# A change to a kernel

A Trainium2 kernel in raw Bass. Each change is traced through the code before it is run; then its result is given, and at the end why.

## The inputs

From the reference program:

~~~python
kernel_name = 'mk_adaln_d2_jaxref_r8_28c836'
~~~

The reference program's inputs, by name, type and shape:

~~~text
L0_attn_x: float32 [8, 256, 128]
L0_attn_w_qkv: float32 [384, 128]
L0_attn_w_gated: float32 [128, 128]
L0_attn_w_proj: float32 [128, 128]
L0_attn_gn_weight: float32 [128]
L0_attn_gn_bias: float32 [128]
L0_ffn_Wg: float32 [128, 8]
L0_ffn_W1: float32 [8, 128, 512]
L0_ffn_b1: float32 [8, 512]
L0_ffn_W2: float32 [8, 512, 128]
L0_ffn_b2: float32 [8, 128]
L0_c: float32 [8, 128]
L0_wmod: float32 [128, 768]
L1_attn_Wq: float32 [128, 128]
L1_attn_Wk: float32 [128, 128]
L1_attn_Wv: float32 [128, 128]
L1_attn_Wo: float32 [128, 128]
L1_ffn_router_w: float32 [8, 128]
L1_ffn_router_b: float32 [8]
L1_ffn_gate_w: float32 [8, 512, 128]
L1_ffn_up_w: float32 [8, 512, 128]
L1_ffn_down_w: float32 [8, 128, 512]
L1_c: float32 [8, 128]
L1_wmod: float32 [128, 768]
~~~

## The kernel

This version passes the check below. Parts that the changes do not touch are left out, as marked.

~~~python
from contextlib import ExitStack
from itertools import zip_longest
import numpy as np
import concourse.bass as bass
from concourse import mybir
F32 = mybir.dt.float32
BF16 = mybir.dt.bfloat16
I32 = mybir.dt.int32
U32 = mybir.dt.uint32
ALU = mybir.AluOpType
ACT = mybir.ActivationFunctionType
AX_X = mybir.AxisListType.X
P = 128
NB, T, C = 8, 256, 128
H, HD = 16, 8
E, F = 8, 512
TOK = NB * T
NT = TOK // P
KT = T // P
FK = F // P
CHOICES = 2
TILES = (CHOICES * TOK + E * (P - 1)) // P
RING = 4
EPS = 1e-5
FLOOR = 0.25
BIG = 3.0e38
PARTS = 3
HALF_ROWS = 64
MAX_ROW = 48
HH = H // 2
SLOTS = 12
MAX_LATE = 3
LAST_LOADS = 4
LANES = 4
STACKS = 4
TWO_ONES = float(np.array([0x3F803F80], np.uint32).view(np.float32)[0])
CONST_COLS = [("ident", P), ("causal", P), ("same_head", P),
# ... lines 38 to 43 left out
CONST_N = _o
D_MAJOR = np.arange(C).reshape(H, HD).T.reshape(-1)
# ... lines 46 to 79 left out
def rows_by_output(w):
    return w.reshape(2, 2, 4, HD, C).transpose(0, 2, 1, 3, 4).reshape(C, C)
def uses_of(r):
    return (TILES - r + RING - 1) // RING
LAYER0_TOTAL = {
    **dict.fromkeys(("x_t_ps", "h_t", "v_ps", "x_mid", "out_ps", "w_out", "o_t", "h_mul",
                     "h2_ps", "h2_t", "logits_ps", "logits", "qk_ps", "var", "rstd",
                     "mix3_", "mixed_x", "v_"), NB),
    **dict.fromkeys(("stats", "mv", "xh", "h_tok", "mix1_", "mixed"), 2 * NB),
# ... lines 89 to 105 left out
        for base in (name[:at], name[:at - 1]):
# ... lines 107 to 116 left out
def at_least(eng, sem, count, base=0):
    if count > 0:
        eng.wait_ge(sem, count + base)
def cnt(b):
    return max(0, min(b + 1, NB))
def adaln_layers(nc, ins, out):
    ctx = ExitStack()
    with ctx:
        def sb(name, shape, dt=F32):
            return ctx.enter_context(nc.sbuf_tensor(name, [P] + shape, dt))
        def dram(name, shape, dt=F32):
            return nc.dram_tensor(name, shape, dt, kind="Internal").ap()
        handle = Named(lambda name: ctx.enter_context(nc.semaphore(name)))
        sem = Named(lambda name: handle["%s%s" % split_layer(name)[::2]])
        base = Named(lambda name: LAYER0_TOTAL[split_layer(name)[0]] * split_layer(name)[1]
                     if split_layer(name)[0] in LAYER0_TOTAL else 0)
        X = sb("X", [NT, C])
# ... lines 134 to 171 left out
        V = sb("V", [2, KT, 8 * 48])
# ... lines 173 to 188 left out
        den_inv = sb("den_inv", [4, 8])
        logits = sb("logits", [E, NT])
        r_max = sb("r_max", [NT])
        r_min = sb("r_min", [NT])
# ... lines 193 to 265 left out
        bank = [ctx.enter_context(nc.psum_tensor(f"bank{i}", [P, 512], F32)) for i in range(4)]
        pair = [ctx.enter_context(nc.psum_tensor(f"pair{i}", [P, 1024], F32)) for i in range(2)]
        P0, P1, P2, Y0 = bank
        HIDDEN = P1[:, :], P2[:, :]
        UP = Y0[:, :], pair[0][:, 0:512]
        Y_ROWS = pair[0][:, 512:512 + C], pair[1][:, 0:C]
# ... lines 272 to 282 left out
        def is_diagonal(g):
            return g % 3 != 1
# ... lines 285 to 288 left out
        LAG = {0: dict(scores=1, back=2, route=3, last=4, logits=4), 1: dict(max_rows=2, mods=3, back=4, logits=5, last=5)}
        def stages(l, s):
            got = {"front": s, "next": s + 1} | {k: s - v for k, v in LAG[l].items()}
            return {k: (b if 0 <= b < NB else None) for k, b in got.items()}
        def group_at(s, g, lead):
            k = SLOTS * s + g - lead
            return divmod(k, SLOTS) if 0 <= k < NB * SLOTS else (None, None)
        EXP_LEAD = SLOTS + MAX_LATE + SLOTS + SLOTS // 2
        MAX_LEAD = SLOTS + MAX_LATE
        STEPS = {l: range(-1, NB + LAG[l]["last"]) for l in range(2)}
        @block.sync
        def _(sp):
# ... lines 301 to 382 left out
            for s in STEPS[1]:
                b = stages(1, s)
                if b["mods"] is not None:
                    load_mod(1, b["mods"])
                if b["logits"] is not None:
                    store_h(1, b["logits"])
                if b["front"] is not None:
                    store_parts(1, b["front"])
                    load_stacks(1, b["front"])
            load_gb(1)
            ov = out.rearrange("b (k p) c -> p b k c", p=P)
# ... lines 394 to 405 left out
        def _(pe):
# ... lines 407 to 429 left out
            def project_v(l, b, ps):
                for k in range(KT):
                    i = pe.matmul(ps[:, k * P:(k + 1) * P], h_t[:, b % 2, k * P:(k + 1) * P], w_v[:, :],
                                  start=True, stop=True)
                if l == 0:
                    i = pe.matmul(ps[:, T:2 * T], w_gate[:, :], h_t[:, b % 2], start=True, stop=True)
                i.then_inc(sem[f"v_ps{l}"], 1)
# ... lines 437 to 480 left out
            def average_heads(b):
# ... lines 482 to 484 left out
                pe.matmul(P2[:, 0:2], const("head_avg"), gn_mv[:, :], start=True, stop=True).then_inc(sem["gn_avg_ps"], 1)
            def project_out(l, b):
                pe.wait_ge(sem[f"o_t{l}"], base[f"o_t{l}"] + b + 1)
                pe.wait_ge(sem[f"w_out{l}"], base[f"w_out{l}"] + b + 1)
                for k in range(KT):
                    i = pe.matmul(P1[:, k * P:(k + 1) * P], o_t[:, b % 2, k * P:(k + 1) * P], w_out[:, b % 2, :],
                                  start=True, stop=True)
                i.then_inc(sem[f"out_ps{l}"], 1)
            def transpose_h2(l, b):
                pe.wait_ge(sem[f"h_tok{l}"], base[f"h_tok{l}"] + 2 * (b + 1))
                for k in range(KT):
                    i = pe.transpose(P0[:, k * P:(k + 1) * P], h_tok[:, b % 2, k], const("ident"))
                i.then_inc(sem[f"h2_ps{l}"], 1)
# ... lines 498 to 512 left out
            for s in STEPS[0]:
                b = stages(0, s)
                a, m, z, y = b["front"], b["scores"], b["back"], b["route"]
                if a is not None:
                    at_least(pe, sem["rot_a"], cnt(s - 1))
# ... lines 518 to 550 left out
                if z is not None:
                    at_least(pe, sem["rot_b"], cnt(s))
                    at_least(pe, sem["k_tok"], cnt(s - 1))
                    project_out(0, z)
                if m is not None:
                    retention_pv(m, 2)
# ... lines 557 to 582 left out
            def expert_tiles(l):
                def transpose_rows(n, r, uses):
                    pe.wait_ge(sem[f"gathered{r}_{l}"], base[f"gathered{r}_{l}"] + 16 * (uses + 1))
                    pe.transpose(P0[:, 0:P], x_rows[:, r, :], const("ident")).then_inc(sem[f"x_t_e_ps{l}"], 1)
                def first(n, r):
                    pe.wait_ge(sem[f"x_t{l}"], base[f"x_t{l}"] + n + 1)
                    pe.wait_ge(sem[f"w_now{l}"], base[f"w_now{l}"] + 2 * n + 2)
                    if l == 0:
                        at_least(pe, sem["act_hid0"], n - 1)
                    at_least(pe, sem[f"hid_t{l}"], n - 1, base[f"hid_t{l}"])
                    for which, (banks, done) in enumerate(((HIDDEN, f"hidden_ps{l}"), (UP, "up_ps"))[:l + 1]):
                        for k in range(FK):
                            at = banks if l == 1 or k < FK // 2 else UP
                            i = pe.matmul(at[r % 2][:, k * P:(k + 1) * P], w_now[:, r % 2, which, k * P:(k + 1) * P],
                                          x_t[:, r % 2, :], start=True, stop=True)
                        i.then_inc(sem[done], 1)
                def second(n, r):
                    at_least(pe, sem[f"y_rows{l}"], n - 1, base[f"y_rows{l}"])
                    pe.wait_ge(sem[f"w2_now{l}"], base[f"w2_now{l}"] + (n + 1) * (2 - l))
                    if l == 0:
                        pe.wait_ge(sem["act_hid0"], n + 1)
                    pe.wait_ge(sem[f"hid_t{l}"], base[f"hid_t{l}"] + n + 1)
                    for k in range(FK):
                        i = pe.matmul(Y_ROWS[r % 2], hid_t[:, r % 2, k * P:(k + 1) * P], w2_now[:, r % 2, k, :],
                                      start=(k == 0), stop=(k == FK - 1))
                    i.then_inc(sem[f"y_ps{l}"], 1)
                def step(n, r, uses):
                    first(n, r)
                    if exists(n + 1):
                        transpose_rows(n + 1, (r + 1) % RING, uses + (r + 1) // RING)
                    if exists(n - 1):
                        second(n - 1, (r - 1) % RING)
                transpose_rows(0, 0, 0)
                all_tiles(step)
                second(TILES - 1, (TILES - 1) % RING)
# ... lines 618 to 663 left out
                    at_least(pe, sem["softmax_y"], b - 1)
# ... lines 665 to 667 left out
                    out = 2 * t0 + a * P
                    i = pe.matmul(bank[32 * n:32 * n + 32, out:out + P], v_packed[b % 4][:, s0 // P, at:at + 32],
                                  probs[:, g % 4, n * P:(n + 1) * P], start=(g == 0), stop=(g == SLOTS - 1),
                                  skip_group_check=True)
                i.then_inc(sem["pv_1"], 1)
            def max_to_rows(b):
                pe.wait_ge(sem["max_parts"], 2 * (b + 1))
                for k in range(KT):
                    i = pe.transpose(P0[0:2 * H, k * 64:(k + 1) * 64].bitcast(BF16), max_parts[:, b % 2, k], ident_b[:, :])
                i.then_inc(sem["max_t_ps"], 1)
            def output_by_token(b):
                pe.wait_ge(sem["softmax_y"], b + 1)
                for k in range(4):
                    i = pe.transpose(P1[:, k * P:(k + 1) * P], y_keep[:, b % 2, k * P:(k + 1) * P], const("ident"))
                i.then_inc(sem["y_tok_ps"], 1)
            def output_by_channel(b):
                pe.wait_ge(sem["y_tok"], b + 1)
                for k in range(KT):
                    i = pe.transpose(P1[:, k * P:(k + 1) * P], y_tok[:, k, :], const("ident"))
                i.then_inc(sem["o_t_ps"], 1)
            for s in STEPS[1]:
                b = stages(1, s)
                a, mx, z, y = b["front"], b["max_rows"], b["back"], b["logits"]
                for g in range(SLOTS):
                    w, i = group_at(s, g, EXP_LEAD - 1)
                    m, j = group_at(s, g, MAX_LEAD - 1)
                    for _ in zip_longest(exp_scores(w, i) if w is not None else (), max_scores(m, j) if m is not None else ()):
                        pass
                    if m is not None:
                        max_mask(m, j)
                    w, i = group_at(s, g, EXP_LEAD + 2)
                    if w is not None:
                        softmax_pv(w, i)
                    if g == 0 and a is not None:
                        at_least(pe, sem["max_t"], cnt(s - 3))
                        at_least(pe, sem["logits1"], cnt(s - 6), base["logits1"])
                        transpose_x(1, a)
                    if g == 1 and a is not None:
                        project_qk(1, a)
                    if g == 1 and z is not None:
                        at_least(pe, sem["v_1"], cnt(s - 1), base["v_1"])
                        output_by_token(z)
                    if g == 4 and mx is not None:
                        at_least(pe, sem["part1_1"], cnt(s), base["part1_1"])
                        at_least(pe, sem["rest1_1"], cnt(s), base["rest1_1"])
                        at_least(pe, sem["logits1"], cnt(s - 6), base["logits1"])
                        max_to_rows(mx)
                    if g == 4 and z is not None:
                        output_by_channel(z)
                    if g == 6 and z is not None:
                        project_out(1, z)
                    if g == 7 and y is not None:
                        at_least(pe, sem["part1_1"], cnt(s), base["part1_1"])
                        at_least(pe, sem["rest1_1"], cnt(s), base["rest1_1"])
                        at_least(pe, sem["max_t"], cnt(s - 2))
                        at_least(pe, sem["logits1"], cnt(s - 6), base["logits1"])
                        transpose_h2(1, y)
                    if g == 8 and a is not None:
                        at_least(pe, sem["x_mid1"], cnt(s - 4), base["x_mid1"])
                        project_v(1, a, P1)
                    if g == 9 and y is not None:
                        route_logits(1, y)
            routing(1)
            expert_tiles(1)
        @block.vector
        def _(ve):
            def norm_stats(l, which, b):
                tag = f"{l}_{which}"
                for k in range(KT):
                    ve.bn_stats(stats[:, which, k], X[:, b * KT + k, :]).then_inc(sem[f"stats{tag}"], 1)
                ve.wait_ge(sem[f"stats{tag}"], base[f"stats{tag}"] + 2 * (b + 1))
                for k in range(KT):
                    ve.bn_aggr(mv[:, which, k], stats[:, which, k]).then_inc(sem[f"mv{tag}"], 1)
                ve.wait_ge(sem[f"mv{tag}"], base[f"mv{tag}"] + 2 * (b + 1))
                ve.tensor_scalar(var_eps[:, which, :], mv[:, which, :, 1], EPS, None, ALU.add).then_inc(sem[f"var{tag}"], 1)
            def norm_apply(l, which, b):
                tag = f"{l}_{which}"
                ve.wait_ge(sem[f"rstd{tag}"], base[f"rstd{tag}"] + b + 1)
                if which == 0:
                    at_least(ve, sem[f"x_t_ps{l}"], cnt(b - 2), base[f"x_t_ps{l}"])
                else:
                    at_least(ve, sem[f"h_mul{l}"], cnt(b - 2), base[f"h_mul{l}"])
                for k in range(KT):
                    ve.tensor_scalar(xh[:, which, b % 2, k], X[:, b * KT + k, :], mv[:, which, k, 0:1], rstd[:, which, k:k + 1],
                                     ALU.subtract, ALU.mult).then_inc(sem[f"xh{tag}"], 1)
            def read_logits(l, b):
                ve.wait_ge(sem[f"logits_ps{l}"], base[f"logits_ps{l}"] + b + 1)
                dst = logits[:, :, b * KT:(b + 1) * KT].rearrange("p e k -> p k e")
                src = (P2, P0)[l][:, 0:KT * E].rearrange("p (k e) -> p k e", e=E)
                if l == 0:
                    ve.tensor_copy(dst, src).then_inc(sem[f"logits{l}"], 1)
                else:
                    ve.tensor_tensor(dst, src, router_b[:, :].unsqueeze(1).broadcast_to((P, KT, E)), ALU.add)\
                      .then_inc(sem[f"logits{l}"], 1)
            def add_to_x(l, b):
                ve.wait_ge(sem[f"out_ps{l}"], base[f"out_ps{l}"] + b + 1)
                xs = X[:, b * KT:(b + 1) * KT, :]
                ve.tensor_tensor(xs, P1[:, 0:T].rearrange("p (k c) -> p k c", k=KT), xs, ALU.add)\
                  .then_inc(sem[f"x_mid{l}"], 1)
# ... lines 767 to 820 left out
            norm_stats(0, 0, 0)
            norm_apply(0, 0, 0)
            ve.wait_ge(sem["mod_t_ps"], 1)
            kinds = lambda t: t.rearrange("p l (n k) b -> p l n k b", k=3)
# ... lines 825 to 838 left out
            for s in STEPS[0]:
                b = stages(0, s)
                a, m, z, y = b["front"], b["scores"], b["back"], b["route"]
                if b["logits"] is not None:
                    read_logits(0, b["logits"])
                if z is not None:
                    group_stats(z)
                if m is not None:
                    mask_scores(m, 0)
                if y is not None:
                    norm_apply(0, 1, y)
                if m is not None:
                    mask_scores(m, 1)
# ... lines 852 to 855 left out
                if z is not None:
                    group_apply(z)
                n = b["next"]
                if n is not None and n > 0:
                    if n == 1:
# ... lines 861 to 865 left out
                if n is not None and n > 0:
                    norm_apply(0, 0, n)
                if m is not None:
                    mask_scores(m, 3)
# ... lines 870 to 874 left out
            def routing(l):
# ... lines 876 to 882 left out
                L = logits[:, :, :]
                ve.wait_ge(sem[f"logits{l}"], base[f"logits{l}"] + NB)
                if l == 0:
                    ve.wait_ge(sem["bf16_consts"], 5)
# ... lines 887 to 959 left out
            def expert_tiles(l):
                def copy_second(n, r):
                    e = ve.value_load(tile_exp[0:1, bass.ds(n, 1)], min_val=0, max_val=E - 1)
                    ve.tensor_copy(w2_now[:, r % 2], W2[:, bass.ds(e, 1), :, :].rearrange("p e k c -> p (e k) c"))\
                      .then_inc(sem[f"w2_now{l}"], 1)
                    if l == 0:
                        ve.tensor_copy(b2_now[:, r % 2, :], B2[:, bass.ds(e, 1), :]).then_inc(sem["w2_now0"], 1)
                def keep_rows(n, r, uses):
                    if l == 0:
                        ve.wait_ge(sem["w2_now0"], 2 * n + 2)
                    at_least(ve, sem[(f"tile_out{r}", f"scattered{r}_1")[l]], 16 * uses)
                    ve.wait_ge(sem[f"y_ps{l}"], base[f"y_ps{l}"] + n + 1)
                    if l == 0:
                        ve.tensor_tensor(y_rows[:, r, :], Y_ROWS[r % 2], b2_now[:, r % 2, :], ALU.add).then_inc(sem["y_rows0"], 1)
                    else:
                        ve.tensor_copy(y_rows[:, r, :], Y_ROWS[r % 2]).then_inc(sem["y_rows1"], 1)
                def step(n, r, uses):
                    at_least(ve, sem[f"y_ps{l}"], n - 1, base[f"y_ps{l}"])
                    if l == 0:
                        ve.wait_ge(sem["w_now0"], 2 * n + 2)
                        ve.wait_ge(sem["hidden_ps0"], n + 1)
                        for k in range(FK // 2):
                            i = ve.tensor_scalar(hid_t[:, r % 2, k * P:(k + 1) * P], HIDDEN[r % 2][:, k * P:(k + 1) * P],
                                                 b_now[:, r, k:k + 1], 0.0, ALU.add, ALU.max)
                        i.then_inc(sem["hid_t0"], 1)
                    else:
                        ve.wait_ge(sem["act_hid1"], base["act_hid1"] + n + 1)
                        ve.wait_ge(sem["up_ps"], n + 1)
                        ve.tensor_tensor(hid_t[:, r % 2, :], UP[r % 2], hid_g[:, r % 2, :], ALU.mult).then_inc(sem["hid_t1"], 1)
                    if exists(n - 1):
                        keep_rows(n - 1, (r - 1) % RING, uses - (r == 0))
                    if l == 0:
                        at_least(ve, sem["y_rows0"], n)
                    if exists(n + 1):
                        copy_second(n + 1, r + 1)
                ve.wait_ge(sem[f"tile_exp{l}"], base[f"tile_exp{l}"] + 1)
                ve.wait_ge(sem[f"experts{l}_in"], 16 * (2 * E + 2 * (l == 0)))
                copy_second(0, 0)
                all_tiles(step)
                keep_rows(TILES - 1, (TILES - 1) % RING, (TILES - 1) // RING)
            def mix(l, b):
                for k in range(KT):
                    ve.wait_ge(sem[f"mix1_{l}"], base[f"mix1_{l}"] + 2 * b + k + 1)
                    at_least(ve, sem[f"mix3_{l}"], b, base[f"mix3_{l}"])
                    ve.scalar_tensor_tensor(out=y_mix2[:, k, :], in0=y_pair[:, b % 2, 1, k],
                                            scalar=weight[:, 1, b * KT + k:b * KT + k + 1], in1=y_mix[:, k, :],
                                            op0=ALU.mult, op1=ALU.add).then_inc(sem[f"mixed{l}"], 1)
            def mix_into_x(l, b):
                ve.wait_ge(sem[f"mix3_{l}"], base[f"mix3_{l}"] + b + 1)
                xs = X[:, b * KT:(b + 1) * KT, :]
                ve.tensor_tensor(xs, xs, y_mix3[:, :, :], ALU.add).then_inc(sem[f"mixed_x{l}"], 1)
            routing(0)
            expert_tiles(0)
            def max_of(b, g):
                ve.wait_ge(sem["scores_max"], SLOTS * b + g + 1)
                if g == 0:
                    at_least(ve, sem["max_parts"], 2 * b)
                ps = pair[0][:, (g % 2) * 512:(g % 2 + 1) * 512]
                a, i = divmod(g, SLOTS // 2)
                if i < 2:
                    ve.tensor_reduce(row_max[:, 0, HH * a + 4 * i:HH * a + 4 * i + 4], ps.rearrange("p (h s) -> p h s", h=4),
                                     AX_X, ALU.max).then_inc(sem["maxed"], 1)
                else:
                    at = HH * a + 2 * (i - 2)
                    ve.tensor_reduce(row_max[:, 1, at:at + 2], ps.rearrange("p (h s) -> p h s", h=2), AX_X, ALU.max)\
                      .then_inc(sem["maxed"], 1)
            def split_max(b):
                ve.wait_ge(sem["maxed"], SLOTS * (b + 1))
                at_least(ve, sem["max_t_ps"], cnt(b - 2))
                hi, lo = (max_parts[:, b % 2].rearrange("p k (h r) -> p r k h", r=2)[:, r] for r in range(2))
                ve.tensor_scalar(hi, row_max[:, :, :], -1.0, None, ALU.mult).then_inc(sem["max_hi"], 1)
                ve.wait_ge(sem["max_hi"], b + 1)
                ve.scalar_tensor_tensor(out=lo, in0=row_max[:, :, :], scalar=-1.0, in1=hi, op0=ALU.mult, op1=ALU.subtract)\
                  .then_inc(sem["max_parts"], 2)
            def rest_of_qk(b):
                ve.wait_ge(sem["part1_1"], base["part1_1"] + b + 1)
                at_least(ve, sem["part3_1"], cnt(b - 2), base["part3_1"])
                ve.tensor_tensor(rest[:, b % 2, :], P0[:, :], parts[:, b % 2, 0, :], ALU.subtract).then_inc(sem["rest1_1"], 1)
            def divide(b):
                ve.wait_ge(sem["y_tok_ps"], b + 1)
                by_head = P1[:, :].rearrange("p (r x) -> p r x", x=16)
                ve.reciprocal(den_inv[:, :, :].rearrange("p k r -> p (k r)"), by_head[:, :, HD]).then_inc(sem["den_inv"], 1)
                ve.wait_ge(sem["den_inv"], b + 1)
                at_least(ve, sem["o_t_ps"], b)
                ve.tensor_tensor(y_tok[:, :, :].rearrange("p k c -> p (k c)").rearrange("p (r x) -> p r x", x=HD), by_head[:, :, 0:HD],
                                 den_inv[:, :, :].rearrange("p k r -> p (k r)").unsqueeze(2).broadcast_to((P, 32, HD)), ALU.mult)\
                  .then_inc(sem["y_tok"], 1)
            for s in STEPS[1]:
                b = stages(1, s)
                a, z, y, n = b["front"], b["back"], b["logits"], b["next"]
                if s == -1:
                    mix(0, 0)
                    mix_into_x(0, 0)
                    ve.wait_ge(sem["mixed_x0"], 1)
                    norm_stats(1, 0, 0)
                    mix(0, 1)
                    norm_apply(1, 0, 0)
                    mix_into_x(0, 1)
                for g in range(SLOTS):
                    m, i = group_at(s, g, MAX_LEAD)
                    if m is not None:
                        max_of(m, i)
                        if i == SLOTS - 1:
                            split_max(m)
                    if g == 0 and n is not None and n > 0:
                        ve.wait_ge(sem["mixed_x0"], n + 1)
                        norm_stats(1, 0, n)
                    if g == 2 and a is not None:
                        rest_of_qk(a)
                    if g == 2 and z is not None:
                        divide(z)
                    if g == 5 and n is not None and n > 0:
                        norm_apply(1, 0, n)
                    if g == 9 and 0 <= s and s + 2 < NB:
                        mix(0, s + 2)
                    if g == 7 and z is not None:
                        add_to_x(1, z)
                        ve.wait_ge(sem["x_mid1"], base["x_mid1"] + z + 1)
                        norm_stats(1, 1, z)
                    if g == 9 and z is not None:
                        norm_apply(1, 1, z)
                    if g == 10 and y is not None:
                        read_logits(1, y)
                    if g == 11 and 0 <= s and s + 2 < NB:
                        mix_into_x(0, s + 2)
            routing(1)
            expert_tiles(1)
            for b in range(NB + 2):
                if b < NB:
                    for k in range(KT):
                        i = b * KT + k
                        ve.wait_ge(sem["mix1_1"], base["mix1_1"] + i + 1)
                        ve.scalar_tensor_tensor(out=last_mix2[:, i, :], in0=last_pair[:, 1, i, :], scalar=weight[:, 1, i:i + 1],
                                                in1=last_mix1[:, i, :], op0=ALU.mult, op1=ALU.add).then_inc(sem["mixed1"], 1)
                if b >= 2:
                    xs = slice((b - 2) * KT, (b - 1) * KT)
                    ve.wait_ge(sem["mix3_1"], base["mix3_1"] + b - 1)
                    ve.tensor_tensor(X[:, xs, :], X[:, xs, :], last_mix3[:, xs, :], ALU.add).then_inc(sem["mixed_x1"], 1)
        @block.scalar
        def _(act):
            def modulate(l, b):
                act.wait_ge(sem[f"x_t_ps{l}"], base[f"x_t_ps{l}"] + b + 1)
                at_least(act, sem[f"v_ps{l}"], cnt(b - 2), base[f"v_ps{l}"])
                if b == 0 and l == 0:
                    act.wait_ge(sem["mod_t"], 8)
                act.activation(h_t[:, b % 2], P0[:, 0:T], ACT.Identity, bias=mod_t[:, l, 0, b:b + 1],
                               scale=mod_t[:, l, 1, b:b + 1]).then_inc(sem[f"h_t{l}"], 1)
            def split_heads(b):
                act.wait_ge(sem["qk0"], b + 1)
                at_least(act, sem["scores0"], 4 * cnt(b - 2))
                for j in range(4):
                    i = act.activation(q_heads[b % 2][:, j, :], qk[:, b % 3, 0:T], ACT.Copy, scale=const("quad")[:, j:j + 1])
                i.then_inc(sem["q_heads"], 1)
            def first_part(l, b):
                at_least(act, sem[f"parts_out{l}_{b % 2}"], 16 * (b // 2), base[f"parts_out{l}_{b % 2}"])
                act.wait_ge(sem["qk_ps1"], base["qk_ps1"] + b + 1)
                act.copy(parts[:, b % 2, 0, :], P0[:, :]).then_inc(sem["part1_1"], 1)
            def second_part(l, b):
                act.wait_ge(sem[f"rest1_{l}"], base[f"rest1_{l}"] + b + 1)
                act.copy(parts[:, b % 2, 1, :], rest[:, b % 2, :]).then_inc(sem[f"part2_{l}"], 1)
            def keep_h2(l, b):
                act.wait_ge(sem[f"h2_ps{l}"], base[f"h2_ps{l}"] + b + 1)
                at_least(act, sem[f"logits_ps{l}"], b, base[f"logits_ps{l}"])
                act.copy(h2_t[:, :], P0[:, 0:T]).then_inc(sem[f"h2_t{l}"], 1)
            for l in range(2):
                act.dma_start(c_t[:, l, :], ins[f"c_t{l}"]).then_inc(sem["c_in"], 16)
# ... lines 1126 to 1135 left out
            for s in STEPS[0]:
                b = stages(0, s)
                a, m, z, y = b["front"], b["scores"], b["back"], b["route"]
                if a is not None:
                    modulate(0, a)
# ... lines 1141 to 1176 left out
            def expert_tiles(l):
                def keep_x_t(n, r):
                    act.wait_ge(sem[f"x_t_e_ps{l}"], base[f"x_t_e_ps{l}"] + n + 1)
                    act.copy(x_t[:, r % 2, :], P0[:, 0:P]).then_inc(sem[f"x_t{l}"], 1)
                def copy_first(n, r, e):
                    if l == 0:
                        act.copy(b_now[:, r, :], B1[:, bass.ds(e, 1), :].rearrange("p e k -> p (e k)")).then_inc(sem["w_now0"], 1)
                        act.copy(w_now[:, r % 2, 0, :], W1[:, bass.ds(e, 1), :].rearrange("p e f -> p (e f)"))\
                           .then_inc(sem["w_now0"], 1)
                    else:
                        act.copy(w_now[:, r % 2, 0, :], W1[:, bass.ds(e, 1), :].rearrange("p e f -> p (e f)"))\
                           .then_inc(sem["w_now1"], 1)
                        act.copy(w_now[:, r % 2, 1, :], W_up[:, bass.ds(e, 1), :].rearrange("p e f -> p (e f)"))\
                           .then_inc(sem["w_now1"], 1)
                def expert_of(n):
                    return act.value_load(tile_exp[0:1, bass.ds(n, 1)], min_val=0, max_val=E - 1)
                def step(n, r, uses):
                    e = expert_of(n + 2) if exists(n + 2) else None
                    if l == 0:
                        act.wait_ge(sem["w_now0"], 2 * n + 2)
                        act.wait_ge(sem["hidden_ps0"], n + 1)
                        at_least(act, sem["y_ps0"], n - 1)
                        for k in range(FK // 2, FK):
                            i = act.activation(hid_t[:, r % 2, k * P:(k + 1) * P], UP[r % 2][:, k * P:(k + 1) * P],
                                               ACT.Relu, bias=b_now[:, r, k:k + 1])
                        i.then_inc(sem["act_hid0"], 1)
                    else:
                        at_least(act, sem["hid_t1"], n - 1, base["hid_t1"])
                        act.wait_ge(sem["hidden_ps1"], base["hidden_ps1"] + n + 1)
                        act.activation(hid_g[:, r % 2, :], HIDDEN[r % 2], ACT.Silu).then_inc(sem["act_hid1"], 1)
                    if exists(n + 1):
                        keep_x_t(n + 1, r + 1)
                    if exists(n + 2):
                        copy_first(n + 2, (r + 2) % RING, e)
                act.wait_ge(sem[f"tile_exp{l}"], base[f"tile_exp{l}"] + 1)
                act.wait_ge(sem[f"experts{l}_in"], 16 * (2 * E + 2 * (l == 0)))
                if l == 1:
                    act.wait_ge(sem["up_in"], 16 * E)
                for n in range(2):
                    copy_first(n, n, expert_of(n))
                    if n == 0:
                        keep_x_t(0, 0)
                all_tiles(step)
            def gap_exp_of(l):
                act.wait_ge(sem[f"gap{l}"], base[f"gap{l}"] + 1)
                act.activation(gap_exp[:, :], gap[:, :], ACT.Exp).then_inc(sem[f"gap_exp{l}"], 1)
            def mix1(l, b):
                act.wait_ge(sem[f"pair_in{l}_{b % 2}"], base[f"pair_in{l}_{b % 2}"] + 64 * (b // 2 + 1))
                act.wait_ge(sem[f"weights{l}"], base[f"weights{l}"] + 1)
                for k in range(KT):
                    at_least(act, sem[f"mixed{l}"], 2 * (b - 1) + k + 1, base[f"mixed{l}"])
                    act.activation(y_mix[:, k, :], y_pair[:, b % 2, 0, k], ACT.Copy, scale=weight[:, 0, b * KT + k:b * KT + k + 1])\
                       .then_inc(sem[f"mix1_{l}"], 1)
            act.wait_ge(sem["scores0"], 4 * NB)
            b2 = ins["b2"].rearrange("(a e) c -> a (e c)", a=1)
            act.dma_start(B2[:, :, :].rearrange("p e c -> p (e c)"), b2.broadcast_to((P, E * C))).then_inc(sem["experts0_in"], 16)
            gap_exp_of(0)
            expert_tiles(0)
            act.wait_ge(sem["y_ps0"], TILES)
            act.wait_ge(sem["w_now0"], 2 * TILES)
            act.wait_ge(sem["w2_now0"], 2 * TILES)
            for s in STEPS[1]:
                b = stages(1, s)
                a, z, mx, y = b["front"], b["back"], b["max_rows"], b["logits"]
                def keep_v():
                    act.wait_ge(sem["v_ps1"], base["v_ps1"] + a + 1)
                    if a == 0:
                        act.wait_ge(sem["v_ones"], 8)
                    at_least(act, sem["pv_1"], SLOTS * cnt(a - 4), base["pv_1"])
                    to = v_packed[a % 4].rearrange("p k (q x) -> p (k q) x", q=8)
                    got = P1[:, 0:T].rearrange("p (k a j n d) -> p (k a) n j d", k=KT, a=2, j=2, n=4)
                    for j in range(2):
                        i = act.copy(to[:, :, 32 * j:32 * j + HD].rearrange("p (m n) d -> p m n d", n=4), got[:, :, :, j])
                    i.then_inc(sem["v_1"], 1)
                def stack_max(b):
                    act.wait_ge(sem["max_t"], b + 1)
                    at_least(act, sem["scores_exp"], SLOTS * cnt(b - STACKS))
                    for a in range(2):
                        rows = slice(a * HALF_ROWS + MAX_ROW, (a + 1) * HALF_ROWS)
                        act.dma_start(q_half[rows, b % STACKS, :].rearrange("p (h t) -> p h t", h=HH),
                                     max_t[a * H:(a + 1) * H, b % 2, :].unsqueeze(1).broadcast_to((H, HH, T)))\
                          .then_inc(sem[f"max_in{b % 2}"], 16)
                if s == -1:
                    mix1(0, 0)
                    mix1(0, 1)
                if 0 <= s - 1 < E:
                    load_expert(1, s - 1)
                for g in range(SLOTS):
                    w, i = group_at(s, g, EXP_LEAD)
                    if w is not None:
                        act.wait_ge(sem["scores_exp"], SLOTS * w + i + 1)
                        at_least(act, sem["pv_1"], SLOTS * w + i - 3, base["pv_1"])
                        act.activation(probs[:, i % 4, :], half_bank(i), ACT.Exp, scale=float(HD) ** -0.5)\
                           .then_inc(sem["exped"], 1)
                    if g == 0 and a is not None:
                        modulate(1, a)
                    if g == 0 and z is not None:
                        act.wait_ge(sem["pv_1"], base["pv_1"] + SLOTS * (z + 1))
                        at_least(act, sem["y_tok_ps"], cnt(z - 2))
                        act.copy(y_keep[:, z % 2, :], (Y0, P2)[z % 2][:, :]).then_inc(sem["softmax_y"], 1)
                    if g == 2 and a is not None:
                        first_part(1, a)
                    if g == 3 and a is not None:
                        second_part(1, a)
                    if g == 4 and mx is not None:
                        act.wait_ge(sem["max_t_ps"], mx + 1)
                        at_least(act, sem[f"max_in{mx % 2}"], 32 * (mx // 2))
                        act.copy(max_t[0:2 * H, mx % 2, :], P0[0:2 * H, 0:P].bitcast(BF16)).then_inc(sem["max_t"], 1)
                    if g == 5 and mx is not None:
                        stack_max(mx)
                    if g == 5 and z is not None:
                        act.wait_ge(sem["o_t_ps"], z + 1)
                        at_least(act, sem["out_ps1"], cnt(z - 2), base["out_ps1"])
                        act.copy(o_t[:, z % 2, :], P1[:, 0:T]).then_inc(sem["o_t1"], 1)
                    if g == 7 and 0 <= s and s + 2 < NB:
                        mix1(0, s + 2)
                    if g == 8 and y is not None:
                        keep_h2(1, y)
                    if g == 9 and a is not None:
                        keep_v()
            gap_exp_of(1)
            expert_tiles(1)
            act.wait_ge(sem["weights1"], base["weights1"] + 1)
            for i in range(NT):
                if i % (NT // LAST_LOADS) == 0:
                    act.wait_ge(sem[f"last_in{i // (NT // LAST_LOADS)}"], 32)
                act.activation(last_mix1[:, i, :], last_pair[:, 0, i, :], ACT.Copy, scale=weight[:, 0, i:i + 1])\
                   .then_inc(sem["mix1_1"], 1)
        @block.gpsimd
        def _(gp):
            def inverse_root(l, which, b):
                gp.wait_ge(sem[f"var{l}_{which}"], base[f"var{l}_{which}"] + b + 1)
                gp.tensor_tensor(rstd[:, which, :], var_eps[:, which, :], half_neg[:, :], ALU.pow)\
                  .then_inc(sem[f"rstd{l}_{which}"], 1)
            def modulate_rows(l, b):
                gp.wait_ge(sem[f"xh{l}_1"], base[f"xh{l}_1"] + 2 * (b + 1))
                gp.wait_ge(sem[f"mod_bc{b % 4}_{l}"], base[f"mod_bc{b % 4}_{l}"] + 16 * (b // 4 + 1))
                wide = lambda k: mod_bc[:, b % 4, k * C:(k + 1) * C].unsqueeze(1).broadcast_to((P, KT, C))
                at_least(gp, sem[f"h_stored{l}_{b % 2}"], 16 * (b // 2), base[f"h_stored{l}_{b % 2}"])
                at_least(gp, sem[f"h2_ps{l}"], cnt(b - 2), base[f"h2_ps{l}"])
                gp.tensor_tensor(h_tmp[:, :, :], xh[:, 1, b % 2], wide(2), ALU.mult).then_inc(sem[f"h_mul{l}"], 1)
                gp.wait_ge(sem[f"h_mul{l}"], base[f"h_mul{l}"] + b + 1)
                gp.tensor_tensor(h_tok[:, b % 2], h_tmp[:, :, :], wide(1), ALU.add).then_inc(sem[f"h_tok{l}"], 2)
            def scale_w_out(l, b):
                if b == 0 and l == 0:
                    gp.wait_ge(sem["late_in"], 16 * 5)
                if b == 0 and l == 1:
                    gp.wait_ge(sem["w1_in"], 48)
                gp.wait_ge(sem[f"mod_bc{b % 4}_{l}"], base[f"mod_bc{b % 4}_{l}"] + 16 * (b // 4 + 1))
                at_least(gp, sem[f"out_ps{l}"], cnt(b - 2), base[f"out_ps{l}"])
                gp.tensor_tensor(w_out[:, b % 2, :], w_proj[:, :], mod_bc[:, b % 4, 0:C], ALU.mult).then_inc(sem[f"w_out{l}"], 1)
            def third_part(l, b):
                gp.wait_ge(sem[f"part2_{l}"], base[f"part2_{l}"] + b + 1)
                gp.tensor_tensor(parts[:, b % 2, 2, :], rest[:, b % 2, :], parts[:, b % 2, 1, :], ALU.subtract)\
                  .then_inc(sem[f"part3_{l}"], 1)
            gp.wait_ge(sem["first_memsets"], 3)
            inverse_root(0, 0, 0)
            for r in range(4):
                gp.memset(v_wide[r][:, :, :], 0.0).then_inc(sem["v_clear"], 1)
            gp.memset(ones_b[:, :], 1.0).then_inc(sem["bf16_consts"], 1)
            gp.wait_ge(sem["consts_in"], 16)
            for dst, name in ((before_b, "before"), (iota_b, "iota"), (ident_b, "ident"), (tile_id_b, "tile_id")):
# ... lines 1339 to 1343 left out
            for s in STEPS[0]:
                b = stages(0, s)
                a, m, z, y, n = b["front"], b["scores"], b["back"], b["route"], b["next"]
                if z is not None:
                    scale_w_out(0, z)
# ... lines 1349 to 1360 left out
                if n is not None and n > 0:
                    inverse_root(0, 0, n)
                if y is not None:
                    modulate_rows(0, y)
                if z is not None:
                    inverse_root(0, 1, z)
            def expert_tiles(l):
                def gather(n):
                    at_least(gp, sem[f"x_t_e_ps{l}"], n - RING + 1, base[f"x_t_e_ps{l}"])
                    gp.indirect_dma_start(out=x_rows[:, n % RING, :], out_offset=None, in_=h_d[l],
                                          in_offset=bass.IndirectOffsetOnAxis(ap=src_row[:, n:n + 1], axis=0))\
                      .then_inc(sem[f"gathered{n % RING}_{l}"], 16)
                def scatter(n):
                    gp.wait_ge(sem[f"y_rows{l}"], base[f"y_rows{l}"] + n + 1)
                    gp.indirect_dma_start(out=ye_d[l], out_offset=bass.IndirectOffsetOnAxis(ap=dst_row[:, n:n + 1], axis=0),
                                          in_=y_rows[:, n % RING, :], in_offset=None)\
                      .then_inc(sem[f"scattered{n % RING}_{l}"], 16)
                gp.wait_ge(sem[f"gap{l}"], base[f"gap{l}"] + 4)
                gp.tensor_tensor(hot_vals[:, :, 1, :], hot_tile[:, :, :],
                                 tile_id_b[:, :].unsqueeze(2).broadcast_to((P, CHOICES * NT, TILES)), ALU.mult)\
                  .then_inc(sem[f"hot_vals{l}"], 1)
                gp.wait_ge(sem[f"src_row{l}"], base[f"src_row{l}"] + 1)
                for r in range(2):
                    gp.wait_ge(sem[f"h_stored{l}_{r}"], base[f"h_stored{l}_{r}"] + 16 * (NB // 2))
                for n in range(RING):
                    gather(n)
                if l == 1:
                    gp.wait_ge(sem["dst_row1"], base["dst_row1"] + 1)
                for n in range(TILES):
                    if n + RING < TILES:
                        gather(n + RING)
                    if l == 1:
                        scatter(n)
                if l == 0:
                    gp.wait_ge(sem["y_rows0"], TILES)
            def gather_pair(b, i):
                a, k = i // KT, i % KT
                if b == 0 and i == 0:
                    for r in range(RING):
                        gp.wait_ge(sem[f"tile_out{r}"], 16 * uses_of(r))
                at_least(gp, sem["mixed0"], 2 * cnt(b - 2))
                gp.indirect_dma_start(out=y_pair[:, b % 2, a, k], out_offset=None, in_=ye_d[0],
                                      in_offset=bass.IndirectOffsetOnAxis(
                                          ap=slot_i[:, a * NT + b * KT + k:a * NT + b * KT + k + 1], axis=0))\
                  .then_inc(sem[f"pair_in0_{b % 2}"], 16)
            def mix3(l, b):
                if b == 0:
                    gp.wait_ge(sem[f"gb_bc{l}"], base[f"gb_bc{l}"] + 16)
                gp.wait_ge(sem[f"mixed{l}"], base[f"mixed{l}"] + 2 * (b + 1))
                at_least(gp, sem[f"mixed_x{l}"], b, base[f"mixed_x{l}"])
                gp.tensor_tensor(y_mix3[:, :, :], y_mix2[:, :, :], gb_bc[:, b, :].unsqueeze(1).broadcast_to((P, KT, C)),
                                 ALU.mult).then_inc(sem[f"mix3_{l}"], 1)
            expert_tiles(0)
            for r in range(4):
                gp.memset(v_packed[r][:, :, :], 1.0).then_inc(sem["v_ones"], 1)
            gp.wait_ge(sem["v_ones"], 4)
            for r in range(4):
                gp.memset(v_packed[r].rearrange("p k (q x) -> p (k q) x", q=8)[:, :, 16:32], 0.0).then_inc(sem["v_ones"], 1)
            for s in STEPS[1]:
                b = stages(1, s)
                a, z, n = b["front"], b["back"], b["next"]
                if s == -1:
                    for c in range(2):
                        for i in range(CHOICES * KT):
                            gather_pair(c, i)
                    mix3(0, 0)
                    inverse_root(1, 0, 0)
                    mix3(0, 1)
                for g in range(SLOTS):
                    w, i = group_at(s, g, EXP_LEAD)
                    if w is not None and is_diagonal(i):
                        gp.wait_ge(sem["exped"], SLOTS * w + i + 1)
                        cells = probs[:, i % 4, :].rearrange("p (n t) -> p n t", t=P)
                        gp.affine_select(out=cells, in_=cells, compare_op=ALU.is_ge, fill=0.0, base=0,
                                         pattern=[[0, 4], [1, P]], channel_multiplier=-1)\
                          .then_inc(sem["probs_causal"], 1)
                    if g in (0, 1, 3, 5) and 0 <= s and s + 2 < NB:
                        gather_pair(s + 2, (0, 1, 3, 5).index(g))
                    if g == 1 and n is not None and n > 0:
                        inverse_root(1, 0, n)
                    if g == 2 and z is not None:
                        scale_w_out(1, z)
                    if g == 4 and a is not None:
                        third_part(1, a)
                    if g == 10 and 0 <= s and s + 2 < NB:
                        mix3(0, s + 2)
                    if g == 7 and z is not None:
                        inverse_root(1, 1, z)
                    if g == 10 and z is not None:
                        modulate_rows(1, z)
            expert_tiles(1)
            gp.wait_ge(sem["gb_bc1"], base["gb_bc1"] + 16)
            for b in range(NB):
                rows = slice(b * KT, (b + 1) * KT)
                gp.wait_ge(sem["mixed1"], base["mixed1"] + 2 * (b + 1))
                gp.tensor_tensor(last_mix3[:, rows, :], last_mix2[:, rows, :],
                                 gb_bc[:, b, :].unsqueeze(1).broadcast_to((P, KT, C)), ALU.mult).then_inc(sem["mix3_1"], 1)
def kernel(**inputs):
    import concourse.bacc as bacc
    from concourse.bass_utils import run_bass_kernel_spmd
    a = {k: np.asarray(v) for k, v in inputs.items()}
    pair_swap = np.arange(C) ^ 1
    w_qkv = a["L0_attn_w_qkv"]
    q_w, k_w, v_w = w_qkv[0:C], w_qkv[C:2 * C], w_qkv[2 * C:]
    order = D_MAJOR
    consts, rotary = shape_constants()
    arrays = {
        "x": a["L0_attn_x"],
        "consts": consts, "rotary": rotary,
        "c_t0": a["L0_c"].T, "c_t1": a["L1_c"].T,
        "wmod0": a["L0_wmod"], "wmod1": a["L1_wmod"],
        "w_qk0": np.concatenate([q_w.T, k_w.T], 1),
        "w_qks": np.concatenate([q_w[pair_swap].T, k_w[pair_swap].T], 1),
        "w_v0": v_w.T,
        "w_gate": a["L0_attn_w_gated"].T,
        "w_proj0": a["L0_attn_w_proj"].T,
        "gn": np.stack([a["L0_attn_gn_weight"], a["L0_attn_gn_bias"]], 1),
        "router_w0": a["L0_ffn_Wg"],
        "w1": a["L0_ffn_W1"], "b1": a["L0_ffn_b1"].reshape(E, FK, P).transpose(2, 0, 1), "w2": a["L0_ffn_W2"], "b2": a["L0_ffn_b2"],
        "w_qk1": np.concatenate([a["L1_attn_Wq"][order].T, a["L1_attn_Wk"][order].T], 1),
        "w_v1": a["L1_attn_Wv"].T,
        "w_proj1": rows_by_output(a["L1_attn_Wo"].T),
        "router_w1": a["L1_ffn_router_w"].T, "router_b": a["L1_ffn_router_b"],
        "gate_w": a["L1_ffn_gate_w"].transpose(0, 2, 1),
        "up_w": a["L1_ffn_up_w"].transpose(0, 2, 1),
        "down_w": a["L1_ffn_down_w"].transpose(0, 2, 1),
    }
    arrays = {k: np.ascontiguousarray(v) for k, v in arrays.items()}
    nc = bacc.Bacc("TRN2", target_bir_lowering=False, num_devices=1)
    ins = {k: nc.dram_tensor(f"in_{k}", v.shape, mybir.dt.from_np(v.dtype), kind="ExternalInput").ap()
           for k, v in arrays.items()}
    out = nc.dram_tensor("out_x", (NB, T, C), F32, kind="ExternalOutput").ap()
# ... lines 1493 to 1496 left out
~~~

## The check

Each version is built for the chip and then run in the instruction-level simulator with its race detector on. The run must end, and the outputs must be finite and agree with the reference within bounds. A version can fail by a data race, a semaphore race, a deadlock, NaN or inf, wrong values, a read of memory that it has not written, or a refusal by the build. The simulator fills memory that was never written with NaN and refuses most reads of bytes that still belong to an earlier tile.

## Change 1, to the kernel above

~~~diff
--- before.py
+++ after.py
@@ -706,23 +706,24 @@
                         project_qk(1, a)
                     if g == 1 and z is not None:
                         at_least(pe, sem["v_1"], cnt(s - 1), base["v_1"])
+                        at_least(pe, sem["x_mid1"], cnt(s - 5), base["x_mid1"])
                         output_by_token(z)
                     if g == 4 and mx is not None:
                         at_least(pe, sem["part1_1"], cnt(s), base["part1_1"])
                         at_least(pe, sem["rest1_1"], cnt(s), base["rest1_1"])
                         at_least(pe, sem["logits1"], cnt(s - 6), base["logits1"])
                         max_to_rows(mx)
-                    if g == 4 and z is not None:
+                    if g == 5 and z is not None:
                         output_by_channel(z)
-                    if g == 6 and z is not None:
-                        project_out(1, z)
                     if g == 7 and y is not None:
                         at_least(pe, sem["part1_1"], cnt(s), base["part1_1"])
                         at_least(pe, sem["rest1_1"], cnt(s), base["rest1_1"])
                         at_least(pe, sem["max_t"], cnt(s - 2))
                         at_least(pe, sem["logits1"], cnt(s - 6), base["logits1"])
                         transpose_h2(1, y)
-                    if g == 8 and a is not None:
+                    if g == 7 and z is not None:
+                        project_out(1, z)
+                    if g == 9 and a is not None:
                         at_least(pe, sem["x_mid1"], cnt(s - 4), base["x_mid1"])
                         project_v(1, a, P1)
                     if g == 9 and y is not None:
@@ -1052,36 +1053,34 @@
                     mix_into_x(0, 0)
                     ve.wait_ge(sem["mixed_x0"], 1)
                     norm_stats(1, 0, 0)
-                    mix(0, 1)
                     norm_apply(1, 0, 0)
-                    mix_into_x(0, 1)
                 for g in range(SLOTS):
                     m, i = group_at(s, g, MAX_LEAD)
                     if m is not None:
                         max_of(m, i)
                         if i == SLOTS - 1:
                             split_max(m)
-                    if g == 0 and n is not None and n > 0:
+                    if g == 2 and a is not None:
+                        rest_of_qk(a)
+                    if g == 3 and z is not None:
+                        divide(z)
+                    if g == 4 and n is not None and n > 0:
+                        mix(0, n)
+                    if g == 6 and n is not None and n > 0:
+                        mix_into_x(0, n)
+                    if g == 7 and n is not None and n > 0:
                         ve.wait_ge(sem["mixed_x0"], n + 1)
                         norm_stats(1, 0, n)
-                    if g == 2 and a is not None:
-                        rest_of_qk(a)
-                    if g == 2 and z is not None:
-                        divide(z)
-                    if g == 5 and n is not None and n > 0:
-                        norm_apply(1, 0, n)
-                    if g == 9 and 0 <= s and s + 2 < NB:
-                        mix(0, s + 2)
-                    if g == 7 and z is not None:
+                    if g == 8 and z is not None:
                         add_to_x(1, z)
                         ve.wait_ge(sem["x_mid1"], base["x_mid1"] + z + 1)
                         norm_stats(1, 1, z)
-                    if g == 9 and z is not None:
+                    if g == 9 and n is not None and n > 0:
+                        norm_apply(1, 0, n)
+                    if g == 10 and z is not None:
                         norm_apply(1, 1, z)
                     if g == 10 and y is not None:
                         read_logits(1, y)
-                    if g == 11 and 0 <= s and s + 2 < NB:
-                        mix_into_x(0, s + 2)
             routing(1)
             expert_tiles(1)
             for b in range(NB + 2):
@@ -1237,7 +1236,7 @@
             act.wait_ge(sem["w2_now0"], 2 * TILES)
             for s in STEPS[1]:
                 b = stages(1, s)
-                a, z, mx, y = b["front"], b["back"], b["max_rows"], b["logits"]
+                a, z, mx, y, n = b["front"], b["back"], b["max_rows"], b["logits"], b["next"]
                 def keep_v():
                     act.wait_ge(sem["v_ps1"], base["v_ps1"] + a + 1)
                     if a == 0:
@@ -1258,7 +1257,6 @@
                           .then_inc(sem[f"max_in{b % 2}"], 16)
                 if s == -1:
                     mix1(0, 0)
-                    mix1(0, 1)
                 if 0 <= s - 1 < E:
                     load_expert(1, s - 1)
                 for g in range(SLOTS):
@@ -1284,15 +1282,15 @@
                         act.copy(max_t[0:2 * H, mx % 2, :], P0[0:2 * H, 0:P].bitcast(BF16)).then_inc(sem["max_t"], 1)
                     if g == 5 and mx is not None:
                         stack_max(mx)
-                    if g == 5 and z is not None:
+                    if g == 6 and z is not None:
                         act.wait_ge(sem["o_t_ps"], z + 1)
                         at_least(act, sem["out_ps1"], cnt(z - 2), base["out_ps1"])
                         act.copy(o_t[:, z % 2, :], P1[:, 0:T]).then_inc(sem["o_t1"], 1)
-                    if g == 7 and 0 <= s and s + 2 < NB:
-                        mix1(0, s + 2)
+                    if g == 1 and n is not None and n > 0:
+                        mix1(0, n)
                     if g == 8 and y is not None:
                         keep_h2(1, y)
-                    if g == 9 and a is not None:
+                    if g == 10 and a is not None:
                         keep_v()
             gap_exp_of(1)
             expert_tiles(1)
@@ -1425,7 +1423,6 @@
                             gather_pair(c, i)
                     mix3(0, 0)
                     inverse_root(1, 0, 0)
-                    mix3(0, 1)
                 for g in range(SLOTS):
                     w, i = group_at(s, g, EXP_LEAD)
                     if w is not None and is_diagonal(i):
@@ -1434,19 +1431,19 @@
                         gp.affine_select(out=cells, in_=cells, compare_op=ALU.is_ge, fill=0.0, base=0,
                                          pattern=[[0, 4], [1, P]], channel_multiplier=-1)\
                           .then_inc(sem["probs_causal"], 1)
-                    if g in (0, 1, 3, 5) and 0 <= s and s + 2 < NB:
-                        gather_pair(s + 2, (0, 1, 3, 5).index(g))
-                    if g == 1 and n is not None and n > 0:
-                        inverse_root(1, 0, n)
                     if g == 2 and z is not None:
                         scale_w_out(1, z)
                     if g == 4 and a is not None:
                         third_part(1, a)
-                    if g == 10 and 0 <= s and s + 2 < NB:
-                        mix3(0, s + 2)
-                    if g == 7 and z is not None:
+                    if g == 5 and n is not None and n > 0:
+                        mix3(0, n)
+                    if g in (6, 7, 9, 10) and 0 <= s and s + 2 < NB:
+                        gather_pair(s + 2, (6, 7, 9, 10).index(g))
+                    if g == 8 and n is not None and n > 0:
+                        inverse_root(1, 0, n)
+                    if g == 8 and z is not None:
                         inverse_root(1, 1, z)
-                    if g == 10 and z is not None:
+                    if g == 11 and z is not None:
                         modulate_rows(1, z)
             expert_tiles(1)
             gp.wait_ge(sem["gb_bc1"], base["gb_bc1"] + 16)
~~~

### Trace

**Step 1, the diff by hunk.**
- PE: adds an `x_mid1 >= cnt(s-5)` wait before `output_by_token`. `output_by_channel` moves g4 to g5. `project_out` moves g6 to g7, after `transpose_h2`. `project_v` moves g8 to g9. All of these write P1 except `transpose_h2` (P0).
- Vector prologue: drops `mix(0,1)` and `mix_into_x(0,1)` at s=-1.
- Vector loop: `divide` g3, `mix(0,n)` g4, `mix_into_x(0,n)` g6, `norm_stats(1,0,n)` g7, `add_to_x`/`norm_stats(1,1,z)` g8, `norm_apply(1,0,n)` g9, `norm_apply(1,1,z)` g10. Touches X, y_mix2, mv, rstd, xh, P1.
- Scalar: adds the name `n`; `mix1(0,1)` leaves the prologue; `o_t` copy g6, `mix1(0,n)` g1, `keep_v` g10.
- GpSimd: `mix3(0,1)` leaves the prologue; `mix3(0,n)` g5, gathers of pair s+2 at g6, 7, 9, 10, both `inverse_root` at g8, `modulate_rows` g11.

**Step 2, bank P1.** In step s the order is `output_by_token(z)`, `divide`, `output_by_channel`, `o_t` copy, `project_out`, `add_to_x`, `project_v`, `keep_v`, with z=s-4.
- Token transpose to `divide`: `ve.wait_ge(sem["y_tok_ps"], b + 1)`.
- `divide` to channel transpose: `pe.wait_ge(sem["y_tok"], b + 1)`; the `den_inv` wait shows that the first P1 read ended.
- Channel transpose to copy: `o_t_ps`. Copy to `project_out`: `o_t1`. Then `out_ps1`, and `x_mid1 >= cnt(s-4)` before `project_v`.
- `keep_v(s-1)` to the next token transpose: `v_1 >= cnt(s-1)`.

Is there a gap once `front` is None? At s=9, `project_v` did not run at s=8, so its `x_mid1` wait is absent. The added wait asks cnt(4)=5, and `add_to_x(1,4)` at s=8 gives the fifth increment. At s=11 cnt(6)=7, given at s=10. The added line orders it.

For s<4 this `v_1` wait does not run. `project_v(a)` follows `project_qk(a)`, whose waits are left out. On Scalar, `keep_v(a-1)` at g10 stands before `modulate(1,a)` at g0 of the next step, the same relative order as g9 then g0. The Trainium skill describes the ScalarE queue as strict FIFO. The move adds no new overlap here.

**Step 3, bank P0.** `transpose_h2(1,y)` keeps its waits on `part1_1`, `rest1_1`, `max_t` and `logits1`. `h_tok1 >= base+2(y+1)` is met by `modulate_rows(1, s-5)` at g11 of step s-1. `keep_h2` g8, `route_logits` g9 and `read_logits` g10 stay put.

**Step 4, which blocks get mixed.** Before: 0 and 1 in the prologue, 2..7 at s=0..5. Now: 0 in the prologue and n=s+1 for s=0..6, that is 1..7. All four parts (mix1, mix, mix3, mix_into_x) use the same n condition. The gathers remain 0 and 1 in the prologue and s+2=2..7 for s=0..5. Totals are unchanged: mixed0 16, mix3_0 8, mixed_x0 8.

**Step 5, y_pair.** Can the gather of pair s+2 overwrite pair s in slot s%2 before it is read?
- `at_least(gp, sem["mixed0"], 2 * cnt(b - 2))`: s=0, b=2 asks 2, reached by `mix(0,0)` in the prologue. s=1, b=3 asks 4, reached at s=0 g4. s=5, b=7 asks 12, reached at s=4 g4.
- `mix` waits on `mix1_0`, so the Scalar read of half 0 has ended as well.

The semaphore `pair_in0_{b%2}` takes four increments of 16. `mix1(0,1)` waits 64 on parity 1; `mix1(0,2)` waits 128 on parity 0. Gathers for b+2 start only after `mixed0 >= 2(b+1)`, which lies behind the `mix1` wait for b, so no increment of a later pair can meet an earlier wait.

**Step 6, single buffers y_mix, y_mix2, y_mix3.**
- y_mix[k]: `mix1` at b=1 waits mixed0 >= 1, then 2. At b=7 it waits 13, 14.
- y_mix2: `mix` waits mix3_0 >= b; for b=1 that is the prologue `mix3(0,0)`, for b=7 the one at s=5 g5.
- y_mix3: `mix3` waits mixed_x0 >= b, and mixed0 >= 2(b+1).
- `mix_into_x` waits mix3_0 >= b+1.

Each reuse is held by its consumer's semaphore.

**Step 7, X and the statistics.** `norm_stats(1,0,n)` at g7 would read X[n] straight after its update at g6. `ve.wait_ge(sem["mixed_x0"], n + 1)` stands in between. `norm_apply(1,0,n)` waits rstd1_0, which GpSimd gives at g8 after var1_0. In the prologue, `norm_apply(1,0,0)` waits rstd1_0 = 1 over base, given by `inverse_root(1,0,0)` after `mix3(0,0)`; losing `mix(0,1)` removes no needed wait. Group z uses which=1 and group n uses which=0 of stats, mv, var_eps and rstd, so interleaving them does not overlap bytes. rstd[:,0] is rewritten only after var1_0 of n, which Vector raises behind the preceding block's `norm_apply` and the waits of the new `norm_stats`.

**Step 8, xh and h_tok.** xh[0][n%2] waits x_t_ps1 for n-2, done at s-1. xh[1][z%2] waits h_mul1 for z-2. `modulate_rows` waits h_stored and h2_ps for z-2; `transpose_h2` of z-2 runs at step s-1. Last: z=7 at s=11 g11, used at s=12 g7, inside `range(-1, 13)`.

**Step 9, can the engines lock?** Dependencies by slot, middle step s=5 (z=1, n=6, y=0):
- PE g1 needs Scalar g0, whose pv count 24 comes at PE s=4 g10.
- Vector g2 needs Scalar g2 needs PE g1. Vector g3 needs PE g1.
- PE g4 needs `split_max(3)`, Vector k=47, which is g2 (60+g-15=47).
- PE g5 needs Vector g3; Scalar g6 needs PE g5; PE g7 needs Scalar g6 and GpSimd g2.
- Scalar g1 needs gathers of s=4 g10. Vector g4 needs Scalar g1. GpSimd g5 needs Vector g4; Vector g6 needs GpSimd g5.
- Vector g8 needs PE g7; GpSimd g8 needs Vector g8; Vector g9 and g10 need GpSimd g8.
- PE g9 needs Vector g8 and Scalar g8; Scalar g10 needs PE g9; Vector g10 needs PE g9; GpSimd g11 needs Vector g10.

`max_of` in Vector slot g takes scores issued at PE slot g-1 (leads 15 and 14), and Scalar's exponentials likewise (33 and 32). The causal select at GpSimd g takes Scalar g, and stands before GpSimd's moved work. The `softmax_pv` at PE g concerns the exponential of slot g-2. Each printed edge points to an earlier slot, or to an earlier position in the chain of one slot. The waits inside `exp_scores`, `max_scores` and `softmax_pv` are left out; their blocks did not move.

**Step 10, v_packed.** `keep_v(a)` at g10 of step a. The first `softmax_pv` of a is k=12a, at s=a+2, g=11. The overwrite waits pv_1 for a-4, whose last part is at step a-1 g10. Ample room.

**Step 11, names and operands.** `n` is newly unpacked in Scalar from the existing key `next`, and `n is not None and n > 0` guards -1's n=0 and s>=7. No new operand, shape or engine appears. The bodies of `load_mod`, `store_h`, `load_gb` and `load_expert` are not shown. `mod_bc` for b is loaded at step b+3 and used at b+4, a gap the diff leaves as it was.

**Step 12, weighing.** No fault follows from the printed lines. The riskiest new access is `output_by_token` into P1 over a result `add_to_x` may still read at s>=9; `at_least(pe, sem["x_mid1"], cnt(s - 5), base["x_mid1"])` closes it. What risk remains lies in the unshown waits. The forecast is a pass.

Verdict before the run: it passes the check (chance of passing: 89 in 100).

### Result

The version passed the check. It also gave the right result on a Trainium2 chip.

## Why change 1 passed

A near version failed with a data race:

~~~text
PsumBankConflict: PSUM bank conflict (core 0): PE WRITE(bank1) and the earlier DVE READ(bank1) both use PSUM bank 1, partitions 0-31, and nothing orders them: the earlier instruction is DVE instruction #774 and engine PE is only synchronized with DVE instructions through #773.
Prior Instruction I-7029 : DVE TensorTensor wait:S[out_ps]>=15 out=[dt.float32@X_set+1536:[[2048, 128], [1, 256]]] in=[dt.float32@bank1_set:[[512, 128], [1, 256]], dt.float32@X_set+1536:[[2048, 128], [1, 256]]] op=AluOpType.add  update:S[x_mid]++1
[cut]
~~~

From that version to this one:

~~~diff
--- before.py
+++ after.py
@@ -707,4 +707,5 @@
                     if g == 1 and z is not None:
                         at_least(pe, sem["v_1"], cnt(s - 1), base["v_1"])
+                        at_least(pe, sem["x_mid1"], cnt(s - 5), base["x_mid1"])
                         output_by_token(z)
                     if g == 4 and mx is not None:
~~~

The weakest place is bank P1 in the drain, where `project_v` and its `x_mid1` wait have stopped. At s=11, `output_by_token(7)` writes P1 after `add_to_x(1,6)` read it at s=10. The added line asks for `cnt(6)`=7 over base 8, so PE waits for 15, which is that add's increment.

The near version lacks only this line. Its message names the add: `out_ps` >= 15 gives b=6, X offset 1536 = 6·256, and bank1 is P1. The PE write is likely the token transpose at s=11 g1.

Before the change, the order was likely indirect. `inverse_root(1,1,6)` at g7 waited for the variance computed after the add. The last causal select (k=95) followed on GpSimd at s=10 g8, and PE's `softmax_pv` for it ran at g10. The change puts `inverse_root` at g8, behind that select, so the chain no longer covers b=6. For b=5, selects at s=9 g9 and later still follow `inverse_root`. `softmax_pv`'s wait is left out, so this chain is inferred.

The rule comes from the message (two engines on one bank and the same partitions need an order). The Trainium skill's PSUM page agrees.

The trace in hindsight. The forecast was right. Step 2 decided it: it found `project_v`'s wait missing once `front` is None, and computed "At s=11 cnt(6)=7, given at s=10", which is the add named in the near version's message. The trace did not see why the earlier kernel needed no such wait: `inverse_root` at g7 ahead of the last select. Steps 2 and 9 rest partly on left-out waits in `project_qk`, `exp_scores`, `max_scores` and `softmax_pv`, and step 10 on the left-out wait in `softmax_pv` that holds its read of `v_packed` behind `keep_v`; step 11 also leaves `load_mod` unseen. The pass settles these doubts for the checker, and the chip run gave the right result.

To carry over. When work that carries an indirect cross-engine order is moved within a software pipeline, check the drain steps, where later work no longer carries it. Each PSUM bank rewrite there, in a quadrant that another engine reads, needs an order behind the last reader, such as a wait on its own semaphore or a chain that still reaches it.
